# Quantised gated block with residual, then a top-two mixture of experts

A Trainium2 kernel in raw Bass, and a series of changes to it. Each change is traced through the code, then its result is given.

Each engine runs its own program and walks its order list through `in_turn`. For four batches the first part normalises, smooths and quantises the inputs, runs two products around a SiLU gate, adds the residual, and stores the result and its normalised token rows to DRAM. The router then picks two experts per token, and 39 tiles of 128 gathered rows pass through gate, up and down matmuls in high and low halves before each tile is scatter-added into `out`. PSUM banks go round in `Ring` objects: PE waits on `taken` before it fills a bank, and readers wait on `filled`. All order between engines comes from semaphores; the sync engine turns finished scatters into the count `landed`, which guards reuse of the result buffers.

## The inputs

The reference program's inputs, by name, type and shape:

~~~text
x: float32 [4, 512, 512]
fside_BxS2xS2_0: float32 [4, 512, 512]
ctx_1024: float32 [4, 512, 256]
L0_ffn_router_w: float32 [512, 8]
L0_ffn_gate_proj: float32 [8, 512, 256]
L0_ffn_up_proj: float32 [8, 512, 256]
L0_ffn_down_proj: float32 [8, 256, 512]
~~~

## The kernel

This version passes the check below. Parts that the changes do not touch are left out, as marked.

~~~python
from contextlib import ExitStack
from functools import partial
import concourse.bass as bass
from concourse import mybir
F32 = mybir.dt.float32
F16 = mybir.dt.float16
BF16 = mybir.dt.bfloat16
I32 = mybir.dt.int32
ALU = mybir.AluOpType
ACT = mybir.ActivationFunctionType
AX = mybir.AxisListType
P = 128
LN_EPS = 1e-5
EPS = 1e-6
QMAX = 127.0
ROUND = 12582912.0
X_SCALE = 256.0
A_SCALE = 16.0
C_SCALE = 1024.0
LEAST = 1e30
def in_order(text):
    return [(entry.rsplit(" ", 1)[0], int(entry.rsplit(" ", 1)[1])) for entry in text.split(", ")]
EARLY = 9
SP_ORDER = in_order(
# ... lines 25 to 31 left out
POOL_ORDER = in_order(
# ... lines 33 to 40 left out
DVE_ORDER = in_order(
# ... lines 42 to 47 left out
    "smoothing 2 2, moments 2 1, smooth a 2, a scales 2, choose 0, w2 scales 2, product 1 3, place 0, list 0, "
    "table 0, indices 0, product 2 2, w2 columns 3, a columns 3, moments 2 2, x low 0, smoothing 2 3, done 0, "
    "x low 1, smooth a 3, a scales 3, up 0, x low 2, w2 scales 3, up 1, a low 0, choose 1, up 2, product 2 3, "
    "x low 3, a low 1, moments 2 3, x low 4, place 1, a low 2, table 1, up 3, choose 2, x low 5, up 4, a low 3, "
    "place 2, x low 6, list 1, table 2, x low 7, a low 4, up 5, indices 1, x low 8, a low 5, up 6, up 7, a low 6, "
    "up 8, a low 7, a low 8")
ACT_ORDER = in_order(
    "normalise 1 0, high 0, high 1, high 2, rows 1 0, high 3, x up 0, w1 up 0, x transposed 0, w1 transposed 0, "
    "w1 scale row 0, high 4, normalise 1 1, high 5, silu 0, high 6, high 7, high 8, rows 1 1, rows 2 0, x up 1, "
    "w1 up 1, w1 scale row 1, w1 transposed 1, x transposed 1, high 9, high 10, normalise 1 2, high 11, silu 1, "
    "high 12, w2 up 0, a up 0, w2 transposed 0, rows 1 2, w2 scale row 0, high 13, a transposed 0, high 14, high 15, "
    "w1 up 2, w1 scale row 2, w1 transposed 2, x up 2, tokens 0, x transposed 2, normalise 1 3, high 16, rows 2 1, "
    "normalise 2 0, scores 0, high 17, high 18, a up 1, tokens 1, silu 2, rows 1 3, a transposed 1, w2 up 1, "
    "scores 1, w2 transposed 1, w2 scale row 1, x up 3, high 19, high 20, tokens 2, tokens 3, rows 2 2, scores 2, "
    "w1 up 3, scores 3, x transposed 3, w1 transposed 3, high 21, w1 scale row 3, high 22, weigh 0, high 23, w2 up 2, "
    "normalise 2 1, w2 scale row 2, silu 3, w2 transposed 2, a up 2, a transposed 2, tokens 4, tokens 5, x high 0, "
    "x high 1, scores 4, rows 2 3, normalise 2 2, gate 0, x high 2, a up 3, gate 1, a high 0, scores 5, w2 up 3, "
    "a transposed 3, gate 2, w2 transposed 3, w2 scale row 3, x high 3, a high 1, weigh 1, take y 0, tokens 6, "
    "x high 4, scores 6, tokens 7, gate 3, a high 2, scores 7, normalise 2 3, x high 5, gate 4, x high 6, a high 3, "
    "take y 1, weigh 2, x high 7, gate 5, take y 2, a high 4, take y 3, x high 8, a high 5, gate 6, gate 7, take y 4, "
    "gate 8, a high 6, take y 5, take y 6, a high 7, a high 8, take y 7, take y 8")
PE_ORDER = in_order(
    "w1 columns 0, x columns 0, rows 1 0, w2 columns 0, w1 scale row 0, x transposed 0, w1 transposed 0, product 1 0, "
    "x columns 1, w1 columns 1, a columns 0, rows 1 1, rows 2 0, w1 scale row 1, w1 transposed 1, x transposed 1, "
    "product 1 1, w1 columns 2, x columns 2, w2 transposed 0, w2 scale row 0, rows 1 2, a transposed 0, product 2 0, "
    "w1 scale row 2, w1 transposed 2, a columns 1, w2 columns 1, tokens 0, x transposed 2, w1 columns 3, rows 2 1, "
    "x columns 3, scores 0, tokens 1, product 1 2, rows 1 3, a transposed 1, scores 1, w2 transposed 1, "
    "w2 scale row 1, product 2 1, a columns 2, w2 columns 2, tokens 2, tokens 3, scores 2, rows 2 2, scores 3, "
    "x transposed 3, w1 transposed 3, w1 scale row 3, product 1 3, place 0, w2 transposed 2, w2 scale row 2, table 0, "
    "a transposed 2, indices 0, w2 columns 3, product 2 2, tokens 4, a columns 3, tokens 5, scores 4, x low 0, "
    "scores 5, x low 1, rows 2 3, up first 0, up rest 0, x low 2, up first 1, up rest 1, a low 0, up first 2, "
    "up rest 2, x low 3, a transposed 3, w2 scale row 3, w2 transposed 3, a low 1, take y 0, product 2 3, x low 4, "
    "place 1, tokens 6, up first 3, up rest 3, scores 6, tokens 7, a low 2, x low 5, scores 7, table 1, up first 4, "
    "up rest 4, a low 3, x low 6, take y 1, place 2, up first 5, up rest 5, take y 2, x low 7, table 2, a low 4, "
    "take y 3, up first 6, up rest 6, indices 1, x low 8, a low 5, up first 7, up rest 7, take y 4, up first 8, "
    "up rest 8, x low 9, a low 6, take y 5, a low 7, take y 6, a low 8, take y 7, take y 8")
FILLERS = {
    ("w1 columns", 0): 14, ("x columns", 0): 4, ("rows 1", 0): 5, ("w1 scale row", 0): 18, ("rows 1", 1): 3,
    ("rows 2 inverse", 0): 18, ("rows 1", 2): 3, ("product 2", 0): 8, ("sort step", 0): 5, ("sort step", 1): 3,
    ("sort step", 2): 3, ("sort step", 3): 3,
}
class Signals:
    def __init__(self, nc, ctx):
        self.nc, self.ctx, self.made = nc, ctx, {}
    def __call__(self, name):
        if name not in self.made:
            self.made[name] = self.ctx.enter_context(self.nc.semaphore(name))
        return self.made[name]
class Ring:
    def __init__(self, order, banks, filled, taken, uses, every_other=()):
        self.banks, self.filled, self.taken, self.first = banks, filled, taken, {}
        n = 0
        for stage, b in order:
            if stage in uses or (stage, b % 2) in every_other:
                self.first[stage, b] = n
                n += uses.get(stage, 1)
    def before(self, stage, u, b):
        return self.first[stage, b] + u
    def bank(self, n):
        return self.banks[n % len(self.banks)]
    def fill(self, pe, stage, u, b):
        n = self.before(stage, u, b)
        if n >= len(self.banks):
            pe.wait_ge(self.taken, n - len(self.banks) + 1)
        return self.bank(n)
    def empty(self, eng, stage, u, b):
        n = self.before(stage, u, b)
        eng.wait_ge(self.filled, n + 1)
        return self.bank(n)
    def emptied(self, eng, stage, u, b):
        eng.wait_ge(self.taken, self.before(stage, u, b) + 1)
    def done(self, eng, stage, u, b):
        eng.wait_ge(self.filled, self.before(stage, u, b) + 1)
def upto(b, per_batch, j=None):
    return b * per_batch + (per_batch if j is None else j + 1)
def block_kernel(nc, x, w1, w2, router_w, gate_w, up_w, down_w, out):
    B, T, D = x.shape
    O1 = w1.shape[1]
    I = w2.shape[2]
    E, _, F = gate_w.shape
    J = T // P
    C = D // P
    IC = I // P
    FC = F // P
    NT = B * J
    N = B * T
    TOPK = 2
    TILES = (N * TOPK + E * (P - 1)) // P
    K = TOPK
    SLOTS = P // E
    MOST = TILES - EARLY
    GROUPS = [(0, 1), (2,), (3,)]
    group_of = {b: g for g, members in enumerate(GROUPS) for b in members}
    PHASES = ([(0, 0, EARLY, GROUPS[0])] if EARLY else []) + [(len(GROUPS) - 1, EARLY, MOST, range(B))]
    assert O1 == T == D and 2 * I == O1 and C * F == FC * D and E * SLOTS == P and SLOTS * P >= N
    assert EARLY * P <= len(GROUPS[0]) * T * TOPK - E * (P - 1) + P - 1 and B * J == NT and (K + 1) * P <= 512
    tokens_dram = nc.dram_tensor("tokens", (N + P, D), F32).ap()
    with ExitStack() as ctx:
        def sb(name, shape, dt):
            return ctx.enter_context(nc.sbuf_tensor(name, shape, dt))
        def ps(name):
            return ctx.enter_context(nc.psum_tensor(name, [P, 2, 512], F32))
        sem = Signals(nc, ctx)
        TOKEN_ROWS = 3
        WIDE = 8
        gu_hi = sb("gu_hi", [P, E, C, 2 * F], F16)
        gu_lo = sb("gu_lo", [P, E, C, 2 * F], BF16)
        dn_hi = sb("dn_hi", [P, E, FC, D], F16)
        dn_lo = sb("dn_lo", [P, E, FC, D], BF16)
        identf = sb("identf", [P, P], F32)
        below = sb("below", [P, P], BF16)
        onesb = sb("onesb", [P, P], BF16)
        nothing = sb("nothing", [P, P], BF16)
        share = sb("share", [P, P], F32)
        power = sb("power", [P, 2, C], F32)
        rw = sb("rw", [P, C, E], F32)
        rwc = sb("rwc", [P, C, E], F32)
        scores = sb("scores", [P, NT, E], F32)
        gather_at = sb("gather_at", [P, TILES], I32)
        scatter_at = sb("scatter_at", [P, TILES], I32)
        slot_weight = sb("slot_weight", [P, TILES], F32)
        expert_at = sb("expert_at", [P, TILES], I32)
        scatter_after = sb("scatter_after", [P, TILES], I32)
        bank_t, bank_r, bank_q, bank_h = ps("bank_t"), ps("bank_r"), ps("bank_q"), ps("bank_h")
        hold_p = sb("hold_p", [P, TILES], F32)
        hold_v = sb("hold_v", [P, 1], F32)
        preference = sb("preference", [P, E], F32)
        pad_row = sb("pad_row", [P, TILES], F32)
        tile_number = sb("tile_number", [P, TILES], F32)
        expert_base = sb("expert_base", [P, E], F32)
        no_later = sb("no_later", [P, E, E], F32)
        owners = sb("owners", [P, 3, E], F32)
        number = sb("number", [P, P, J], F16)
        values = sb("values", [P, 3, B, K, J], F16)
        partition = sb("partition", [P, 1], F32)
        expert_row = sb("expert_row", [P, 1], F32)
        slot_row = sb("slot_row", [P, 1], F32)
        expert_col = sb("expert_col", [P, 1], F16)
        best = sb("best", [P, K, 2, J], F32)
        pick = sb("pick", [P, K, 2, J], F32)
        work = sb("work", [P, 2, J, E], F32)
        chosen = sb("chosen", [P, 2, K, J, E], F32)
# ... lines 190 to 205 left out
        valid = sb("valid", [P, 2], F32)
        tile_onehot = sb("tile_onehot", [P, TILES], F16)
        before_e = sb("before_e", [P, E, E], F32)
        ends = sb("ends", [P, E], F32)
        left = sb("left", [P, E], F32)
        sorted_out = sb("sorted_out", [P, 5, TILES], F32)
        unused = sb("unused", [P, TILES], F32)
        row_of_slot = sb("row_of_slot", [P, TILES], F32)
        weight_sum = sb("weight_sum", [P, TILES], F32)
        def hold(pool, i):
            pool.tensor_tensor(hold_p[:, i:i + 1], identf[:, 0:1], identf[:, 0:1], ALU.add)
        def spread(ap, shape, axis):
            return ap.unsqueeze(axis).to_broadcast(shape)
        part1 = ExitStack()
        def tmp(name, shape, dt):
            return part1.enter_context(nc.sbuf_tensor(name, shape, dt))
# ... lines 222 to 250 left out
        with ExitStack() as inputs:
            x_in = inputs.enter_context(nc.sbuf_tensor("x_in", [P, J, D], F32))
# ... lines 253 to 265 left out
        def staged(k):
            return stage[:, k % 3].rearrange("p (c f) -> p c f", c=C if k % 3 < 2 else FC)
        def parts(k):
            e, m = k // 3, k % 3
            if m < 2:
                cols = slice(m * F, (m + 1) * F)
                return gu_hi[:, e, :, cols], gu_lo[:, e, :, cols]
            return dn_hi[:, e], dn_lo[:, e]
        def banks(t):
            return [t[:, 0], t[:, 1]]
        sp_order, pool_order, dve_order, act_order, pe_order = (
            SP_ORDER[:], POOL_ORDER[:], DVE_ORDER[:], ACT_ORDER[:], PE_ORDER[:])
        sp_order.insert(sp_order.index(("load w2", 0)) + 1, ("store pad", 0))
        first_late = pool_order.index(("gather", EARLY))
        waiting = [stage for stage in pool_order[first_late + 1:] if stage[0] == "scatter"]
        pool_order = [stage for stage in pool_order if stage not in waiting] + [("gather", EARLY + n) for n in range(1, J)]
        to_scatter = waiting + [("scatter", i) for i in range(EARLY, TILES)]
        act_order.append(("x high", EARLY))
        dve_order.append(("x low", EARLY))
        for i in range(EARLY, TILES):
            if i + J < TILES:
                pool_order.append(("gather", i + J))
            for _ in range(2 if to_scatter[0] not in waiting and i % 3 == 0 else 1):
                if to_scatter and to_scatter[0][1] <= i:
                    pool_order.append(to_scatter.pop(0))
            if i >= EARLY + 2:
                act_order.append(("take y", i - 2))
            if i + 1 < TILES:
                pe_order.append(("x low", i + 1))
                act_order.append(("x high", i + 1))
                dve_order.append(("x low", i + 1))
            pe_order.append(("up first", i))
            if i > EARLY:
                pe_order.append(("a low", i - 1))
                act_order.append(("a high", i - 1))
                dve_order.append(("a low", i - 1))
            pe_order.append(("up rest", i))
            act_order.append(("gate", i))
            dve_order.append(("up", i))
            if i > EARLY:
                pe_order.append(("take y", i - 1))
        act_order += [("take y", TILES - 2), ("a high", TILES - 1), ("take y", TILES - 1)]
        dve_order.append(("a low", TILES - 1))
        pe_order += [("a low", TILES - 1), ("take y", TILES - 1)]
        ring_t = Ring(pe_order, banks(bank_t), sem("t_filled"), sem("t_taken"),
                      {"w1 columns": C, "x columns": C, "w2 columns": IC, "a columns": IC, "x low": 1})
        ring_x = Ring(pe_order, [bank_r[:, 0]], sem("x_row_filled"), sem("x_row_taken"),
                      {"rows 1": 1, "rows 2": 1, "w2 scale row": 1, "place": 1}, [("a low", 0)])
        ring_w = Ring(pe_order, [bank_r[:, 1]], sem("w_row_filled"), sem("w_row_taken"),
                      {"rows 1": 1, "rows 2": 1, "w1 scale row": 1, "table": 1, "indices": 1}, [("a low", 1)])
        ring_q = Ring(pe_order, banks(bank_q), sem("q_filled"), sem("q_taken"),
                      {"x transposed": C, "w1 transposed": C, "a transposed": IC, "w2 transposed": IC,
                       "tokens": 2, "scores": 1, "take y": 1})
        ring_h = Ring(pe_order, banks(bank_h), sem("h_filled"), sem("h_taken"), {"product 1": J, "product 2": J, "up first": 1})
        ring_a = (ring_x, ring_w)
        def xg(i):
            return rows_of_stage[:, i % 3] if i < EARLY else w1_in[:, (i - EARLY) % J, 0:D]
        def xg_before(i):
            if i < EARLY:
                return i - 3 if i >= 3 else None
            return i - J if i >= EARLY + J else None
        IN_STAGE = 6 if EARLY else 0
        def y(i):
            if i < IN_STAGE:
                return rows_of_stage[:, 3 + i % 3]
            n = (i - IN_STAGE) % (2 * J)
            return h[:, n] if n < J else xn[:, n - J, 0:D]
        def y_before(i):
            if i < IN_STAGE:
                return i - 3 if i >= 3 else None
            return i - 2 * J if i >= IN_STAGE + 2 * J else None
        NUMBERS = 4 + B + 1 + len(PHASES) + 4 + 2
        phase_of = [p for p, (_, _, n, _) in enumerate(PHASES) for _ in range(n)]
        def in_turn(order, steps):
            assert {name for name, _ in order} == set(steps)
            for name, b in order:
                steps[name](b)
# ... lines 343 to 346 left out
        def _(sp):
            def load_x(b):
                if b > 0:
                    sp.wait_ge(sem("xn_ready"), upto(b - 1, J))
                    sp.dma_start(x_in[:], x_dram[b]).then_inc(sem("x_in"), 16)
                else:
                    for j in range(J):
                        sp.dma_start(x_in[:, j], x_dram[b][:, j]).then_inc(sem(f"x_piece{j}"), 16)
            def load_w1(b):
                if b > 0:
                    ring_q.done(sp, "w1 transposed", C - 1, b - 1)
                    sp.dma_start(w1_in[:, :, 0:D], w1_dram[b]).then_inc(sem("w1_in"), 16)
                else:
                    for n in range(2):
                        half = slice(n * D // 2, (n + 1) * D // 2)
                        sp.dma_start(w1_in[:, :, half], w1_dram[b][:, :, half]).then_inc(sem(f"w1_half{n}"), 16)
            def load_w2(b):
                if b > 0:
                    ring_q.done(sp, "w2 transposed", IC - 1, b - 1)
                sp.dma_start(w2_in[:, :, 0:I], w2_dram[b]).then_inc(sem("w2_in"), 16)
            def load_x_again(b):
                if b == 0:
                    sp.wait_ge(sem("pad_stored"), 16)
                else:
                    sp.wait_ge(sem(f"x1_stored{b - 1}"), 16)
                    sp.wait_ge(sem("xn2_ready"), upto(b - 1, J))
                    ring_q.done(sp, "tokens", 1, 2 * b - 1)
                sp.dma_start(x1[:], x_dram[b]).then_inc(sem("x_again"), 16)
            def load_expert(k):
                if k >= 3:
                    sp.wait_ge(sem("lo_done"), k - 2)
                sp.dma_start(staged(k), expert_dram[k % 3][k // 3]).then_inc(sem(f"stage_in{k % 3}"), 16)
            def store_x1(b):
                sp.wait_ge(sem("x1_ready"), upto(b, J))
                sp.dma_start(out_dram[b], x1[:]).then_inc(sem(f"x1_stored{b}"), 16)
            def store_tokens(b):
                sp.wait_ge(sem("xn2_ready"), upto(b, J))
                sp.dma_start(tokens_out[b], xn2[:]).then_inc(sem(f"tokens_stored{b}"), 16)
            def store_pad(_):
                sp.wait_ge(sem("zeroed"), 1)
                sp.dma_start(tokens_dram[N:N + P], blank).then_inc(sem("pad_stored"), 16)
            in_turn(sp_order, {"store pad": store_pad, "load x": load_x, "load w1": load_w1, "load w2": load_w2, "load x again": load_x_again,
                               "store x1": store_x1, "store tokens": store_tokens, "load expert": load_expert})
            sp.wait_ge(sem("router_in"), 16)
            for b in range(B):
                sp.wait_ge(sem(f"x1_stored{b}"), 16)
            if EARLY:
                sp.wait_ge(sem("added"), 16 * EARLY)
            sp.sem_inc(sem("landed"), 1)
            for i in range(EARLY, TILES):
                n = i - EARLY
                sp.wait_ge(sem(f"added{n % (2 * J)}"), 16 * (n // (2 * J) + 1))
                sp.sem_inc(sem("landed"), 1)
        @block.gpsimd
        def _(pool):
            pool.memset(identf[:], 0.0).then_inc(sem("blank"), 1)
            pool.memset(below[:], 1.0).then_inc(sem("blank"), 1)
            pool.memset(mean, 1.0 / D).then_inc(sem("mean_made"), 1)
# ... lines 405 to 420 left out
            pool.memset(blank, 0.0).then_inc(sem("zeroed"), 1)
            def iota(t, pattern, start, step):
                pool.iota(t, pattern, base=start, channel_multiplier=step,
                          allow_small_or_imprecise_dtypes=True).then_inc(sem("numbers"), 1)
            def select(t, compare, start, pattern, step):
                pool.affine_select(out=t, in_=t, compare_op=compare, fill=0.0, base=start, pattern=pattern,
                                   channel_multiplier=step).then_inc(sem("numbers"), 1)
            iota(preference[:], [[-1, E]], E, 0)
            iota(expert_base[:], [[SLOTS * P, E]], 0, 0)
# ... lines 430 to 447 left out
            def low(k):
                hi, lo = parts(k)
                pool.wait_ge(sem("hi_done"), k + 1)
                pool.tensor_tensor(lo, staged(k), hi, ALU.subtract).then_inc(sem("lo_done"), 1)
            def deviation(which, b):
# ... lines 453 to 455 left out
                if which == 1 and b > 1:
                    pool.wait_ge(sem("gap_ready"), group_of[b - 2] + 1)
                pool.tensor_scalar(r, v[:, :, 1], LN_EPS, None, ALU.add).then_inc(done, 1)
                pool.tensor_scalar(s, v[:, :, 0], -1.0, None, ALU.mult).then_inc(done, 1)
                pool.wait_ge(done, upto(b, 3, 1))
# ... lines 461 to 473 left out
            def smooth_w1(b):
                ring_w.emptied(pool, "rows 1", 0, b)
                for j in range(0, J, J // 2):
                    rows = w1_in[:, j:j + J // 2, 0:D]
                    pool.tensor_tensor(rows, rows, spread(row_s1[:], [P, J // 2, D], 1), ALU.mult).then_inc(sem("ws_ready"), 1)
            def smooth_w2(b):
                ring_w.emptied(pool, "rows 2", 0, b)
                pool.tensor_tensor(w2_in[:, :, 0:I], w2_in[:, :, 0:I], spread(row_s2[:], [P, J, I], 1), ALU.mult).then_inc(sem("ds_ready"), 1)
            def gate_times_up(b):
                if b > 0:
                    ring_q.done(pool, "a transposed", IC - 1, b - 1)
                for j in range(0, J, 2):
                    pool.wait_ge(sem("silu_done"), upto(b, J // 2, j // 2))
                    pool.tensor_tensor(av[:, j:j + 2, 0:I], h[:, j:j + 2, 0:I], h[:, j:j + 2, I:2 * I], ALU.mult).then_inc(sem("a_ready"), 1)
# ... lines 488 to 495 left out
            def residual(b):
                pool.wait_ge(sem("x_again"), 16 * upto(b, 1))
                for j in range(J):
                    ring_h.emptied(pool, "product 2", j, b)
                    pool.tensor_tensor(x1[:, j], x1[:, j], xn2[:, j], ALU.add).then_inc(sem("x1_ready"), 1)
            started = []
            def gather(i):
                phase = phase_of[i]
                if phase not in started:
                    started.append(phase)
                    pool.wait_ge(sem("pad_stored"), 16)
                    pool.wait_ge(sem("lo_done"), 3 * E)
# ... lines 508 to 511 left out
                if before is not None:
                    ring_t.done(pool, "x low", 0, before)
                rows = tokens_dram[0:T * len(GROUPS[0])] if i < EARLY else tokens_dram
                pool.indirect_dma_start(out=xg(i), out_offset=None, in_=rows,
                                        in_offset=bass.IndirectOffsetOnAxis(ap=gather_at[:, i:i + 1], axis=0)
                                        ).then_inc(sem(f"gathered{i % J}"), 16)
            def scatter(i):
                phase = phase_of[i]
                if i == PHASES[phase][1]:
                    for b in PHASES[phase][3]:
                        pool.wait_ge(sem(f"x1_stored{b}"), 16)
                    pool.wait_ge(sem("scatter_ready"), phase + 1)
                if i < EARLY:
                    if i > 0:
                        pool.wait_ge(sem("added"), 16 * i)
                    landing = sem("added")
                else:
                    before = pool.value_load(scatter_after[0:1, i:i + 1], min_val=1, max_val=MOST)
                    pool.wait_ge(sem("landed"), before)
                    hold(pool, i)
                    landing = sem(f"added{(i - EARLY) % (2 * J)}")
                ring_q.emptied(pool, "take y", 0, i)
                pool.indirect_dma_start(out=out, out_offset=bass.IndirectOffsetOnAxis(ap=scatter_at[:, i:i + 1], axis=0),
                                        in_=y(i), in_offset=None, compute_op=ALU.add).then_inc(landing, 16)
            in_turn(pool_order, {"gather": gather, "scatter": scatter, "deviation 1": partial(deviation, 0), "deviation 2": partial(deviation, 1),
                                 "root 1": partial(root, 0), "root 2": partial(root, 1), "smooth w1": smooth_w1,
                                 "smooth w2": smooth_w2, "gate times up": gate_times_up, "residual": residual, "gap": gap_of, "low": low})
        @block.vector
        def _(dve):
            dve.wait_ge(sem("floors"), 7)
            dve.wait_ge(sem("means"), 1)
            dve.tensor_tensor(rwc[:], rw[:], spread(bank_h[:, 1, 0:E], [P, C, E], 1), ALU.subtract).then_inc(sem("centred"), 1)
            def moments(which, src, b):
                st, m = stats[:, b % 2, which], mv[:, b % 2, which]
                for j in range(J):
                    if which == 0 and b == 0:
                        dve.wait_ge(sem(f"x_piece{j}"), 16)
                    elif which == 0 and j == 0:
                        dve.wait_ge(sem("x_in"), 16 * b)
                    elif which == 1:
                        dve.wait_ge(sem("x1_ready"), upto(b, J, j))
                    dve.bn_stats(st[:, j], src[:, j]).then_inc(sem(f"stats{which}"), 1)
                dve.wait_ge(sem(f"stats{which}"), upto(b, J))
# ... lines 555 to 567 left out
            def weight_columns(stage, which, b):
                done = sem(f"w_clamped{which}")
                column_max(stage, which, 1, b).then_inc(done, 1)
                dve.wait_ge(done, upto(b, 2, 0))
                dve.reciprocal(ratio[which][:, b % 2], clamped[which][:, b % 2, 1]).then_inc(done, 1)
            def row_columns(stage, which, b):
                column_max(stage, which, 0, b).then_inc(sem(f"x_clamped{which}"), 1)
            def smoothing(which, b):
                dve.wait_ge(sem(f"root{which}"), upto(b, 3))
                dve.reciprocal(smooth[which][:, b % 2, 0], smooth[which][:, b % 2, 1]).then_inc(sem(f"smooth{which}"), 1)
# ... lines 578 to 588 left out
            def smooth_x(b):
                row = ring_x.empty(dve, "rows 1", 0, b)
                for j in range(0, J, J // 2):
                    rows = xn[:, j:j + J // 2, 0:D]
                    dve.tensor_tensor(rows, rows, spread(row, [P, J // 2, D], 1), ALU.mult).then_inc(sem("xs_ready"), 1)
                dve.wait_ge(sem("xs_ready"), upto(b, 2))
                dve.sem_inc(ring_x.taken, 1)
            def smooth_a(b):
                row = ring_x.empty(dve, "rows 2", 0, b)
                dve.tensor_tensor(av[:, :, 0:I], av[:, :, 0:I], spread(row[:, 0:I], [P, J, I], 1), ALU.mult).then_inc(sem("as_ready"), 1)
                dve.wait_ge(sem("as_ready"), upto(b, 1))
                dve.sem_inc(ring_x.taken, 1)
# ... lines 601 to 617 left out
            def then(ins):
                steps[0] += 1
                ins.then_inc(sem("route"), 1)
                dve.wait_ge(sem("route"), steps[0])
            def members(g):
                return len(GROUPS[g]), slice(GROUPS[g][0] * J, (GROUPS[g][-1] + 1) * J)
            def choose(g):
# ... lines 625 to 646 left out
                dve.tensor_tensor(mask[:, 0:m * J].rearrange("p (m j) e -> p m j e", j=J), chosen[:, 0:m, 0], chosen[:, 0:m, 1],
                                  ALU.add).then_inc(sem("mask_ready"), 1)
            def after_sort(step):
                g = group_of[step // K]
                if step == K * (GROUPS[g][-1] + 1) - 1:
                    ring_w.done(dve, "table", 0, g)
                else:
                    dve.wait_ge(sem("sorted"), step + 1 - g)
            def place(g):
                m, chunk = members(g)
# ... lines 657 to 667 left out
                dve.scalar_tensor_tensor(out=place_of[:, 0, 0:m], in0=place_of[:, 1, 0:m], scalar=-float(P), in1=pos,
                                         op0=ALU.mult, op1=ALU.add).then_inc(ring_x.taken, 1)
                ring_x.emptied(dve, "place", 0, g)
                for n, b in enumerate(GROUPS[g]):
# ... lines 672 to 728 left out
            def tiles_done(phase):
                then(dve.tensor_tensor(before_e[:], spread(tiles_of[:, 0], [P, E, E], 1), no_later[:], ALU.mult))
                then(dve.tensor_reduce(ends[:], before_e[:], AX.X, ALU.add))
                then(dve.tensor_tensor(left[:], ends[:], tiles_of[:, 0], ALU.subtract))
                then(dve.tensor_scalar(left[:], left[:], -1.0, float(EARLY), ALU.mult, ALU.add))
                then(dve.scalar_tensor_tensor(out=tiles_of[:, 1], in0=left[:], scalar=0.0, in1=tiles_of[:, 0], op0=ALU.max, op1=ALU.min))
            def indices(phase):
# ... lines 736 to 748 left out
                dve.tensor_scalar(scatter_after[:, cols], sorted_out[:, 4, cols], 1.0, None,
                                  ALU.add).then_inc(sem("scatter_ready"), 1)
                then(dve.tensor_tensor(weight_sum[:, cols], sorted_out[:, 1, cols], sorted_out[:, 2, cols], ALU.add))
                dve.tensor_scalar(slot_weight[:, cols], weight_sum[:, cols], 1.0 / (C_SCALE * A_SCALE), None,
# ... lines 753 to 761 left out
            def up(i):
                bank = ring_h.bank(ring_h.before("up first", 0, i))
                dve.wait_ge(sem("gate_done"), i + 1)
                dve.scalar_tensor_tensor(out=gated[i % 2][:], in0=bank[:, F:2 * F], scalar=A_SCALE / X_SCALE,
                                         in1=gated[i % 2][:], op0=ALU.mult, op1=ALU.mult).then_inc(ring_h.taken, 1)
# ... lines 767 to 788 left out
        def _(act):
            act.dma_start(rw[:], router_w.rearrange("(c p) e -> p c e", p=P)).then_inc(sem("router_in"), 16)
            def normalise(which, src, dst, done, b):
                act.wait_ge(sem(f"shift{which}"), upto(b, 1))
                for j in range(J):
                    act.activation(dst[:, j, 0:D], src[:, j], ACT.Identity, bias=shift[:, b % 2, which, j:j + 1],
                                   scale=rstd[:, b % 2, which, j:j + 1]).then_inc(done, 1)
            def normalise1(b):
                if b > 0:
                    ring_q.done(act, "x transposed", C - 1, b - 1)
                normalise(0, x_in, xn, sem("xn_ready"), b)
            def normalise2(b):
                normalise(1, x1, xn2, sem("xn2_ready"), b)
            def take_row(ring, stage, b, dst):
                bank = ring.empty(act, stage, 0, b)
                act.activation(dst, bank[:, 0:dst.shape[1]], ACT.Copy).then_inc(ring.taken, 1)
            def smoothing_row(stage, users, per_batch, dst, b):
                if b > 0:
                    act.wait_ge(sem(users), upto(b - 1, per_batch))
                take_row(ring_w, stage, b, dst)
            def scale_row(ring, stage, product, dst, b):
                if b > 0:
                    ring_h.emptied(act, product, J - 1, b - 1)
                take_row(ring, stage, b, dst)
# ... lines 813 to 818 left out
            def take_transposed(stage, dst, product, b):
                if b > 0:
                    ring_h.done(act, product, J - 1, b - 1)
                for c in range(dst.shape[1]):
                    bank = ring_q.empty(act, stage, c, b)
                    act.activation(dst[:, c], bank, ACT.Identity, bias=-ROUND).then_inc(ring_q.taken, 1)
            def high(k):
                hi, _ = parts(k)
                act.wait_ge(sem(f"stage_in{k % 3}"), 16 * (k // 3 + 1))
                act.activation(hi, staged(k), ACT.Copy).then_inc(sem("hi_done"), 1)
            def silu(b):
                for j in range(0, J, 2):
                    ring_h.emptied(act, "product 1", j + 1, b)
                    act.activation(h[:, j:j + 2, 0:I], h[:, j:j + 2, 0:I], ACT.Silu).then_inc(sem("silu_done"), 1)
            def take_tokens(pair):
                for j in range(2):
                    n = 2 * pair + j
                    if n >= TOKEN_ROWS:
                        ring_q.done(act, "scores", 0, (n - TOKEN_ROWS) // 2)
                    bank = ring_q.empty(act, "tokens", j, pair)
                    act.activation(x1T[:, n % TOKEN_ROWS], bank, ACT.Copy).then_inc(ring_q.taken, 1)
            def take_scores(pair):
                bank = ring_q.empty(act, "scores", 0, pair)
                act.activation(scores[:, 2 * pair:2 * pair + 2], bank[:, 0:2 * WIDE * E].rearrange("p (j w e) -> p j w e", j=2, e=E)[:, :, 0],
                               ACT.Copy).then_inc(ring_q.taken, 1)
            def weigh(g):
                m = len(GROUPS[g])
                members = slice(GROUPS[g][0], GROUPS[g][-1] + 1)
                act.wait_ge(sem("gap_ready"), g + 1)
                act.activation(lean[:, 0:m], gap[:, 0:m], ACT.Tanh, scale=0.5).then_inc(sem("leaning"), 1)
                act.wait_ge(sem("leaning"), g + 1)
                for k in range(K):
                    act.activation(weight[:, 0:m, k], lean[:, 0:m], ACT.Identity, bias=0.5 * C_SCALE,
                                   scale=(0.5 - k) * C_SCALE).then_inc(sem("weights"), 1)
                act.wait_ge(sem("weights"), K * (g + 1))
                act.activation(values[:, 1, members], weight[:, 0:m], ACT.Copy).then_inc(sem("weighed"), 1)
            def x_high(i):
                if i == 0:
                    act.wait_ge(sem("xn_ready"), upto(B - 1, J))
# ... lines 858 to 861 left out
            def gate(i):
                bank = ring_h.empty(act, "up first", 0, i)
                if i >= 2:
                    ring_a[i % 2].done(act, "a low", 0, i - 2)
                act.activation(gated[i % 2][:], bank[:, 0:F], ACT.Silu, scale=1.0 / X_SCALE).then_inc(sem("gate_done"), 1)
            def a_high(i):
                bank = ring_a[i % 2].empty(act, "a low", 0, i)
                if i >= 2:
                    ring_q.done(act, "take y", 0, i - 2)
                act.activation(aT[i % 2][:, 0].rearrange("p c t -> p (c t)"), bank[:, 0:F], ACT.Copy).then_inc(sem("a_high"), 1)
            def take_y(i):
# ... lines 873 to 877 left out
                if before is not None:
                    if before < EARLY:
                        act.wait_ge(sem("added"), 16 * (before + 1))
                    else:
                        act.wait_ge(sem("landed"), before - EARLY + 2)
                bank = ring_q.empty(act, "take y", 0, i)
                act.activation(y(i), bank, ACT.Identity, scale=slot_weight[:, i:i + 1]).then_inc(ring_q.taken, 1)
# ... lines 885 to 899 left out
        def _(pe):
# ... lines 901 to 908 left out
            def keep_busy(bank, stage, b):
                for _ in range(FILLERS.get((stage, b), 0)):
                    pe.matmul(bank, below[:], number[:].rearrange("p l j -> p (l j)"), start=True, stop=True)
# ... lines 912 to 923 left out
            def transposed(ring, stage, src, n, ready, count, b):
                for c in range(n):
# ... lines 926 to 931 left out
                    ins.then_inc(ring.filled, 1)
            def as_row(ring, stage, b, columns, fillers, ready, count):
                bank = ring.fill(pe, stage, 0, b)
                keep_busy(bank, fillers, b)
                pe.wait_ge(ready, count)
                for c in range(columns.shape[1]):
                    ins = pe.transpose(bank[:, c * P:(c + 1) * P], columns[:, c:c + 1].to_broadcast([P, P]), identf[:])
                ins.then_inc(ring.filled, 1)
            def smoothing_rows(stage, which, b):
                as_row(ring_w, stage, b, smooth[which][:, b % 2, 1], stage, sem(f"root{which}"), upto(b, 3))
                as_row(ring_x, stage, b, smooth[which][:, b % 2, 0], stage + " inverse", sem(f"smooth{which}"), upto(b, 1))
            def scale_row(ring, stage, which, b):
                as_row(ring, stage, b, scale[:, b % 2, which, 1], stage, sem(f"inv{which}1"), upto(b, 1))
            def product(stage, lhs, rhs, sources, b):
                for j in range(J):
# ... lines 947 to 953 left out
                    ins.then_inc(ring_h.filled, 1)
            def tokens(pair):
                for j in range(2):
                    n = 2 * pair + j
                    bank = ring_q.fill(pe, "tokens", j, pair)
                    if j == 0:
                        keep_busy(bank, "tokens", pair)
                    pe.wait_ge(sem("x1_ready"), n + 1)
                    for c in range(C):
                        ins = pe.transpose(bank[:, c * P:(c + 1) * P], x1[:, n % J, c * P:(c + 1) * P], identf[:])
                    ins.then_inc(ring_q.filled, 1)
            def router(pair):
                pe.wait_ge(sem("centred"), 1)
                bank = ring_q.fill(pe, "scores", 0, pair)
                keep_busy(bank, "scores", pair)
                ring_q.emptied(pe, "tokens", 1, pair)
                for j in range(2):
                    for c in range(C):
                        ins = pe.matmul(bank[:, j * WIDE * E:(j + 1) * WIDE * E].rearrange("p (w e) -> p w e", e=E),
                                        x1T[:, (2 * pair + j) % TOKEN_ROWS, c * P:(c + 1) * P], spread(rwc[:, c], [P, WIDE, E], 1),
                                        start=(c == 0), stop=(c == C - 1))
                ins.then_inc(ring_q.filled, 1)
            def rank(g):
                m = len(GROUPS[g]) * J
                bank = ring_x.fill(pe, "place", 0, g)
                rank = bank[:, 0:(m + 1) * E].rearrange("p (t e) -> p t e", e=E)
                keep_busy(bank, "place", g)
                if g == 0:
                    pe.wait_ge(sem("share_made"), 1)
                    pe.wait_ge(sem("numbers"), NUMBERS)
                else:
                    pe.wait_ge(sem("base_ready"), g)
                pe.matmul(rank, share[:], spread(base[g][:], [P, m + 1, E], 1), start=True, stop=False)
                pe.wait_ge(sem("mask_ready"), g + 1)
                pe.matmul(rank[:, 0:m], below[:], mask[:, 0:m], start=False, stop=False)
                for t in range(m):
                    ins = pe.matmul(rank[:, t + 1:], onesb[:], mask[:, t:t + 1].to_broadcast([P, m - t, E]),
                                    start=False, stop=(t == m - 1))
                ins.then_inc(ring_x.filled, 1)
            def sort(g):
                bank = ring_w.fill(pe, "table", 0, g)
                steps = K * len(GROUPS[g])
                for n in range(steps):
                    step = K * GROUPS[g][0] + n
                    for _ in range(FILLERS.get(("sort step", step), 0)):
                        if n == 0:
                            pe.matmul(bank, below[:], number[:].rearrange("p l j -> p (l j)"), start=True, stop=True)
                        else:
                            pe.matmul(bank[:, 0:3 * P].rearrange("p (v l) -> p v l", v=3), nothing[:],
                                      number[:, 0:3 * P // J].rearrange("p (v l) j -> p v (l j)", v=3), start=False, stop=False)
                    pe.wait_ge(sem("packed"), step + 1)
                    for j in range(J):
                        ins = pe.matmul(bank[:, 0:3 * P].rearrange("p (v l) -> p v l", v=3), onehot[:, n % K, 1, j // 2, :, j % 2],
# ... lines 1007 to 1079 left out
_INS = ["x", "fside_BxS2xS2_0", "ctx_1024", "L0_ffn_router_w", "L0_ffn_gate_proj", "L0_ffn_up_proj", "L0_ffn_down_proj"]
def kernel(**inputs):
# ... lines 1082 to 1086 left out
    for name in _INS:
        a = np.ascontiguousarray(inputs[name])
        arrays[f"in_{name}"] = a
        args.append(nc.dram_tensor(f"in_{name}", a.shape, mybir.dt.from_np(a.dtype), kind="ExternalInput").ap())
    B, T, D = arrays["in_x"].shape
    E = arrays["in_L0_ffn_router_w"].shape[1]
    tiles = (B * T * 2 + E * (P - 1)) // P
    args.append(nc.dram_tensor("out", (B * T + (tiles + 1) * P, D), F32, kind="ExternalOutput").ap())
# ... lines 1095 to 1098 left out
~~~

## The check

Each version is built for the chip and then run in the instruction-level simulator with its race detector on. The run must end, and the outputs must be finite and agree with the reference within bounds. A version can fail by a data race (a PSUM bank conflict among them), a semaphore race, a deadlock, NaN or inf, wrong values, a read of memory that it has not written, or a refusal by the build. The simulator fills memory that was never written with NaN and refuses most reads of bytes that still belong to an earlier tile.

## Change 1, to the kernel above

~~~diff
--- before.py
+++ after.py
@@ -280,6 +280,7 @@
         waiting = [stage for stage in pool_order[first_late + 1:] if stage[0] == "scatter"]
         pool_order = [stage for stage in pool_order if stage not in waiting] + [("gather", EARLY + n) for n in range(1, J)]
         to_scatter = waiting + [("scatter", i) for i in range(EARLY, TILES)]
+        LAST = TILES - 1
         act_order.append(("x high", EARLY))
         dve_order.append(("x low", EARLY))
         for i in range(EARLY, TILES):
@@ -288,7 +289,7 @@
             for _ in range(2 if to_scatter[0] not in waiting and i % 3 == 0 else 1):
                 if to_scatter and to_scatter[0][1] <= i:
                     pool_order.append(to_scatter.pop(0))
-            if i >= EARLY + 2:
+            if EARLY + 2 <= i < LAST:
                 act_order.append(("take y", i - 2))
             if i + 1 < TILES:
                 pe_order.append(("x low", i + 1))
@@ -302,11 +303,11 @@
             pe_order.append(("up rest", i))
             act_order.append(("gate", i))
             dve_order.append(("up", i))
-            if i > EARLY:
+            if EARLY < i < LAST - 1:
                 pe_order.append(("take y", i - 1))
-        act_order += [("take y", TILES - 2), ("a high", TILES - 1), ("take y", TILES - 1)]
-        dve_order.append(("a low", TILES - 1))
-        pe_order += [("a low", TILES - 1), ("take y", TILES - 1)]
+        act_order += [("a high", LAST), ("take y", LAST - 2), ("take y", LAST - 1), ("take y", LAST)]
+        dve_order.append(("a low", LAST))
+        pe_order += [("take y", LAST - 2), ("a low", LAST), ("take y", LAST - 1), ("take y", LAST)]
         ring_t = Ring(pe_order, banks(bank_t), sem("t_filled"), sem("t_taken"),
                       {"w1 columns": C, "x columns": C, "w2 columns": IC, "a columns": IC, "x low": 1})
         ring_x = Ring(pe_order, [bank_r[:, 0]], sem("x_row_filled"), sem("x_row_taken"),
@@ -839,7 +840,7 @@
                     act.activation(x1T[:, n % TOKEN_ROWS], bank, ACT.Copy).then_inc(ring_q.taken, 1)
             def take_scores(pair):
                 bank = ring_q.empty(act, "scores", 0, pair)
-                act.activation(scores[:, 2 * pair:2 * pair + 2], bank[:, 0:2 * WIDE * E].rearrange("p (j w e) -> p j w e", j=2, e=E)[:, :, 0],
+                act.activation(scores[:, 2 * pair:2 * pair + 2], bank[:, 0:2 * E].rearrange("p (j e) -> p j e", e=E),
                                ACT.Copy).then_inc(ring_q.taken, 1)
             def weigh(g):
                 m = len(GROUPS[g])
@@ -969,8 +970,7 @@
                 ring_q.emptied(pe, "tokens", 1, pair)
                 for j in range(2):
                     for c in range(C):
-                        ins = pe.matmul(bank[:, j * WIDE * E:(j + 1) * WIDE * E].rearrange("p (w e) -> p w e", e=E),
-                                        x1T[:, (2 * pair + j) % TOKEN_ROWS, c * P:(c + 1) * P], spread(rwc[:, c], [P, WIDE, E], 1),
+                        ins = pe.matmul(bank[:, j * E:(j + 1) * E], x1T[:, (2 * pair + j) % TOKEN_ROWS, c * P:(c + 1) * P], rwc[:, c],
                                         start=(c == 0), stop=(c == C - 1))
                 ins.then_inc(ring_q.filled, 1)
             def rank(g):
~~~

The change reorders the last "take y" and "a high" entries of `act_order` and `pe_order`, and narrows each token tile's router scores in `bank_q` from `WIDE * E` columns to `E`. Two things are to be checked: whether the reordered tails can always advance through `ring_q` and `ring_a`, and whether `take_scores` reads exactly the columns that `router` writes.

`TILES` is (4096 + 8·127) // 128 = 39, so `LAST` is 38. The loops now stop after "take y" 35, and each tail holds 36, 37 and 38 once. From i = 1 on, "take y" i is use 72 + i of `ring_q`'s two banks, so filling 36, 37 and 38 needs 34, 35 and 36 taken. ACT takes 34 and 35 inside the loop, and 36 after ("a high", 38).

That entry waits for "a low" 38 and, by `ring_q.done(act, "take y", 0, i - 2)`, for "take y" 36; PE issues both before "take y" 38. "a low" 38 follows "a low" 36 in `ring_x`, whose "a high" stands at `i` = 37, and "gate" 38 precedes ACT's tail. Neither tail waits on a later entry of the other.

`router` writes `bank[:, j * E:(j + 1) * E]`: with `E` = 8, columns 0–7 and 8–15. The second `start` clears written-bits, not data (the Trainium skill, "PSUM — Partial Sum Buffer"). `take_scores` waits for the increment on the last matmul and splits `bank[:, 0:2 * E]` into the same sixteen columns.

Verdict: it passes the check.

Result: the version passed the check.

## Change 2, to the kernel above

This one passes the check and is taken as given; a later change starts from it.

~~~diff
--- before.py
+++ after.py
@@ -82,9 +82,11 @@
     "take y 3, up first 6, up rest 6, indices 1, x low 8, a low 5, up first 7, up rest 7, take y 4, up first 8, "
     "up rest 8, x low 9, a low 6, take y 5, a low 7, take y 6, a low 8, take y 7, take y 8")
 FILLERS = {
-    ("w1 columns", 0): 14, ("x columns", 0): 4, ("rows 1", 0): 5, ("w1 scale row", 0): 18, ("rows 1", 1): 3,
-    ("rows 2 inverse", 0): 18, ("rows 1", 2): 3, ("product 2", 0): 8, ("sort step", 0): 5, ("sort step", 1): 3,
-    ("sort step", 2): 3, ("sort step", 3): 3,
+    ("w1 columns", 0): 14, ("x columns", 0): 4, ("rows 1", 0): 5, ("w1 scale row", 0): 32, ("x transposed", 0): 6,
+    ("rows 1", 1): 3,
+    ("rows 2 inverse", 0): 18, ("w1 transposed", 1): 6, ("rows 1", 2): 6, ("product 2", 0): 18, ("product 2", 2): 2,
+    ("sort step", 0): 5,
+    ("sort step", 1): 3, ("sort step", 2): 3, ("sort step", 3): 3,
 }
 class Signals:
     def __init__(self, nc, ctx):
~~~

## Change 3, on top of change 1

This one passes the check and is taken as given; a later change starts from it.

~~~diff
--- before.py
+++ after.py
@@ -149,7 +149,6 @@
             return ctx.enter_context(nc.psum_tensor(name, [P, 2, 512], F32))
         sem = Signals(nc, ctx)
         TOKEN_ROWS = 3
-        WIDE = 8
         gu_hi = sb("gu_hi", [P, E, C, 2 * F], F16)
         gu_lo = sb("gu_lo", [P, E, C, 2 * F], BF16)
         dn_hi = sb("dn_hi", [P, E, FC, D], F16)
@@ -171,6 +170,7 @@
         bank_t, bank_r, bank_q, bank_h = ps("bank_t"), ps("bank_r"), ps("bank_q"), ps("bank_h")
         hold_p = sb("hold_p", [P, TILES], F32)
         hold_v = sb("hold_v", [P, 1], F32)
+        last_p = sb("last_p", [P, 1], F32)
         preference = sb("preference", [P, E], F32)
         pad_row = sb("pad_row", [P, TILES], F32)
         tile_number = sb("tile_number", [P, TILES], F32)
~~~

## Change 4, on top of change 2

~~~diff
--- before.py
+++ after.py
@@ -82,10 +82,8 @@
     "take y 3, up first 6, up rest 6, indices 1, x low 8, a low 5, up first 7, up rest 7, take y 4, up first 8, "
     "up rest 8, x low 9, a low 6, take y 5, a low 7, take y 6, a low 8, take y 7, take y 8")
 FILLERS = {
-    ("w1 columns", 0): 14, ("x columns", 0): 4, ("rows 1", 0): 5, ("w1 scale row", 0): 32, ("x transposed", 0): 6,
-    ("rows 1", 1): 3,
-    ("rows 2 inverse", 0): 18, ("w1 transposed", 1): 6, ("rows 1", 2): 6, ("product 2", 0): 18, ("product 2", 2): 2,
-    ("sort step", 0): 5,
+    ("w1 columns", 0): 14, ("x columns", 0): 4, ("rows 1", 0): 5, ("w1 scale row", 0): 30, ("rows 1", 1): 3,
+    ("rows 2 inverse", 0): 18, ("w1 transposed", 1): 6, ("rows 1", 2): 6, ("product 2", 0): 8, ("sort step", 0): 5,
     ("sort step", 1): 3, ("sort step", 2): 3, ("sort step", 3): 3,
 }
 class Signals:
~~~

The change lowers some counts in `FILLERS` and drops the entries for "x transposed" and the later "product 2", keeping "w1 transposed". Two things are to be checked: whether the remaining fillers write only banks that their rings have released and that real results later overwrite, and whether the semaphore waits alone, without the removed fillers' time, order every access.

`keep_busy` issues its matmuls with `start=True, stop=True` and no `then_inc`. For "w1 scale row" 0, `as_row` first calls `ring.fill(pe, stage, 0, b)`: it is use 1 of `ring_w`, so PE waits for one `taken`, that of "rows 1" 0. Thirty fillers then write the bank, the transposes write over it, and only the last transpose raises `ring.filled`. Matmuls complete in program order (the Trainium skill, "TensorE: Matmul & The Clock Gate"), so ACT reads the transposes.

"w1 transposed" 1 and "rows 1" 2 keep six each at the same place. "product 2" 0 falls from eighteen to eight identical writes, which touch no byte that the longer run did not.

The dropped matmuls neither wait nor increment, so every `wait_ge` compares the same counts; PE only reaches its waits sooner. "x transposed" 0 opens `ring_q` on a bank not yet written, and `take_transposed` reads all of it after `filled`. The kernel above does so without that entry, so the real transposes cover every column. No order rested on the fillers' time.

Verdict: it passes the check.

Result: the version passed the check.

## Change 5, on top of change 3

~~~diff
--- before.py
+++ after.py
@@ -149,6 +149,7 @@
             return ctx.enter_context(nc.psum_tensor(name, [P, 2, 512], F32))
         sem = Signals(nc, ctx)
         TOKEN_ROWS = 3
+        WIDE = 8
         gu_hi = sb("gu_hi", [P, E, C, 2 * F], F16)
         gu_lo = sb("gu_lo", [P, E, C, 2 * F], BF16)
         dn_hi = sb("dn_hi", [P, E, FC, D], F16)
@@ -289,7 +290,7 @@
             for _ in range(2 if to_scatter[0] not in waiting and i % 3 == 0 else 1):
                 if to_scatter and to_scatter[0][1] <= i:
                     pool_order.append(to_scatter.pop(0))
-            if EARLY + 2 <= i < LAST:
+            if i >= EARLY + 2:
                 act_order.append(("take y", i - 2))
             if i + 1 < TILES:
                 pe_order.append(("x low", i + 1))
@@ -840,7 +841,7 @@
                     act.activation(x1T[:, n % TOKEN_ROWS], bank, ACT.Copy).then_inc(ring_q.taken, 1)
             def take_scores(pair):
                 bank = ring_q.empty(act, "scores", 0, pair)
-                act.activation(scores[:, 2 * pair:2 * pair + 2], bank[:, 0:2 * E].rearrange("p (j e) -> p j e", e=E),
+                act.activation(scores[:, 2 * pair:2 * pair + 2], bank[:, 0:2 * WIDE * E].rearrange("p (j w e) -> p j w e", j=2, e=E)[:, :, 0],
                                ACT.Copy).then_inc(ring_q.taken, 1)
             def weigh(g):
                 m = len(GROUPS[g])
~~~

The change defines `WIDE` again, lets the loop append "take y" to `act_order` at `LAST` too, and makes `take_scores` read with a stride of `WIDE * E`. Two things are to be checked: whether `act_order` empties each "take y" bank of `ring_q` exactly once, and whether `take_scores` reads the columns that `router` writes.

`TILES` is 39 and `LAST` is 38. At `i` = `LAST` the loop now appends ("take y", `LAST - 2`) to `act_order`, and the tail `act_order += [("a high", LAST), ("take y", LAST - 2), ...` appends it again. `pe_order` fills it once; both copies wait for the same `filled` count, so the second passes as well.

`y(i)` for that tile has n = (36 − 6) % 8 = 6, which is `xn[:, 2, 0:D]`. The first copy writes it and raises `taken`. That releases `ring_q.emptied(pool, "take y", 0, i)`, and the scatter's DMA starts to read `xn`. The second copy's `landed` wait is for 28 − 9 + 2 = 21, the scatter eight tiles earlier. Nothing holds it until the tile's own scatter has landed, so ACT rewrites `xn` under the read: a data race.

At the second place `router` writes columns 0–7 and 8–15, while `take_scores` picks 0–7 and 64–71. These wrong scores are a second fault, but values are compared only once the run has ended, and the race is met during it.

Verdict: it fails with a data race.

Result: the version failed with a data race.

~~~text
RaceCondition: Single-core race (core 0)
WRITE(xn) without proper synchronization with prior op READ(xn) that updates added3 to 64, but this WRITE only waited on added3 >= 48. The prior op is SDMA packets on SWDGE queue 0 (qPoolDynamic) engines 0,1,2,3,4,5,6,7,8,9,10,11,12,13,14,15 (#75 on engine 0).
Prior Instruction I-1150 :  PL DMACopy out=[dt.float32@out_set:[[512, 7168], [1, 512]]] in=[dt.float32@xn_set+1026:[[2052, 128], [1, 512]], dt.int32@scatter_at_set+36:[[39, 128], [1, 1]], R[Pool_last_index_1148]] queue=qPoolDynamic mode=Copy oob_is_err=True cce_op=AluOpType.add single_packet=False ant_dge_precooked=False  update:S[added3]+=16
[cut]
~~~
